# Context prefetch and PSUM-bank hand-off waits in a hand-synchronised gated cross-attention and MoE block

A Trainium2 kernel in raw Bass, reviewed for correctness before it was run.

## The reference

~~~python
import numpy as np
import jax
import jax.numpy as jnp
def _softmax(x, axis=-1):
    return jax.nn.softmax(x, axis=axis)
def _gelu(x):
    return jax.nn.gelu(x, approximate=True)
def _silu(x):
    return jax.nn.silu(x)
def _sigmoid(x):
    return jax.nn.sigmoid(x)
def _layernorm(x, axis=-1, eps=1e-05):
    m = jnp.mean(x, axis=axis, keepdims=True)
    v = jnp.var(x, axis=axis, keepdims=True)
    return (x - m) / jnp.sqrt(v + eps)
def _scatter_add(tgt, idx, src, axis=0):
    return tgt.at[idx].add(src)
def _segment_sum(src, seg, n):
    return jax.ops.segment_sum(src, seg, n)
kernel_name = 'mk_flamingo_gated_d1_seqx_r8_7691e2'
def setup_inputs(seed: int=0):
    np.random.seed(seed)
    _w = jnp.asarray
    def _rec_inputs():
        import jax
        import jax.numpy as jnp
        _rk = jax.random.key(seed)
        x = -0.0002928 + 1 * jax.random.normal(jax.random.fold_in(_rk, 1), (8, 56, 128), jnp.float32)
        _lenS = 56 - jax.random.randint(jax.random.fold_in(_rk, 7), (8,), 0, max(1, 56 // 4) + 1, jnp.int32)
        _lenS2 = 1500 - jax.random.randint(jax.random.fold_in(_rk, 8), (8,), 0, max(1, 1500 // 4) + 1, jnp.int32)
        _ctx_1024P = jax.random.normal(jax.random.fold_in(_rk, 11), (8, 16, 128), jnp.float32)
        _ctx_1024c = jax.random.dirichlet(jax.random.fold_in(_rk, 511), 0.3 * jnp.ones((16,), jnp.float32), (8, 1500))
        _ctx_1024t = jnp.einsum('bsk,bkd->bsd', _ctx_1024c, _ctx_1024P)
        _ctx_1024t = _ctx_1024t * jax.lax.rsqrt(jnp.mean(jnp.square(_ctx_1024t)) + 1e-12) * 0.953939
        ctx_1024 = 2.81802e-05 + 1.00001 * (_ctx_1024t + 0.3 * jax.random.normal(jax.random.fold_in(_rk, 611), (8, 1500, 128), jnp.float32))
        _g = jax.random.normal(jax.random.fold_in(_rk, 9001), (2, 1), jnp.float32)
        _g = jnp.sign(_g) * jnp.maximum(jnp.abs(_g), 1.0) + (_g == 0) * 1.0
        g_xattn = _g[0]
        g_ffn = _g[1]
        return (x, ctx_1024, g_xattn, g_ffn)
    x, ctx_1024, g_xattn, g_ffn = _rec_inputs()
    def _L0_xattn_setup():
        import jax, jax.numpy as jnp
        import numpy as np
        D_MODEL = 128
        N_HEADS = 16
        HEAD_DIM = D_MODEL // N_HEADS
        key = jax.random.key(seed)
        k1, k2, k3, k4, k5, k6 = jax.random.split(key, 6)
        B, T_q, T_kv = (4, 128, 512)
        s = 1.0 / np.sqrt(D_MODEL)
        return {'query': jax.random.normal(k1, (B, T_q, D_MODEL), dtype=jnp.float32), 'kv_source': jax.random.normal(k2, (B, T_kv, D_MODEL), dtype=jnp.float32), 'w_q': jax.random.normal(k3, (D_MODEL, D_MODEL), dtype=jnp.float32) * s, 'w_k': jax.random.normal(k4, (D_MODEL, D_MODEL), dtype=jnp.float32) * s, 'w_v': jax.random.normal(k5, (D_MODEL, D_MODEL), dtype=jnp.float32) * s, 'w_o': jax.random.normal(k6, (D_MODEL, D_MODEL), dtype=jnp.float32) * s}
    _L0_xattn_all = _L0_xattn_setup()
    _L0_xattn_in = {k: v for k, v in _L0_xattn_all.items() if k in ('w_q', 'w_k', 'w_v', 'w_o')}
    del _L0_xattn_all
    def _L0_ffn_setup():
        import jax, jax.numpy as jnp
        import numpy as np
        H = 128
        F = 512
        E = 8
        TOP_K = 2
        B, S = (1, 256)
        key = jax.random.key(seed)
        k0, k1, k2, k3 = jax.random.split(key, 4)
        hidden_states = jax.random.normal(k0, (B, S, H), dtype=jnp.float32)
        gate_w = jax.random.normal(k1, (E, H), dtype=jnp.float32) * 0.02
        gate_up_w = jax.random.normal(k2, (E, 2 * F, H), dtype=jnp.float32) * 0.02
        down_w = jax.random.normal(k3, (E, H, F), dtype=jnp.float32) * 0.02
        return {'hidden_states': hidden_states, 'gate_w': gate_w, 'gate_up_w': gate_up_w, 'down_w': down_w}
    _L0_ffn_all = _L0_ffn_setup()
    _L0_ffn_in = {k: v for k, v in _L0_ffn_all.items() if k in ('gate_w', 'gate_up_w', 'down_w')}
    del _L0_ffn_all
    return {'x': x, 'ctx_1024': ctx_1024, 'g_xattn': g_xattn, 'g_ffn': g_ffn, 'L0_xattn_w_q': _L0_xattn_in['w_q'], 'L0_xattn_w_k': _L0_xattn_in['w_k'], 'L0_xattn_w_v': _L0_xattn_in['w_v'], 'L0_xattn_w_o': _L0_xattn_in['w_o'], 'L0_ffn_gate_w': _L0_ffn_in['gate_w'], 'L0_ffn_gate_up_w': _L0_ffn_in['gate_up_w'], 'L0_ffn_down_w': _L0_ffn_in['down_w']}
def reference(x, ctx_1024, g_xattn, g_ffn, L0_xattn_w_q, L0_xattn_w_k, L0_xattn_w_v, L0_xattn_w_o, L0_ffn_gate_w, L0_ffn_gate_up_w, L0_ffn_down_w):
    import jax
    import jax.numpy as jnp
    def _L0_xattn_ref(query, kv_source, w_q, w_k, w_v, w_o):
        import jax, jax.numpy as jnp
        import numpy as np
        D_MODEL = 128
        N_HEADS = 16
        HEAD_DIM = D_MODEL // N_HEADS
        B, T_q, _ = query.shape
        T_kv = kv_source.shape[1]
        q = (query @ w_q.T).reshape(B, T_q, N_HEADS, HEAD_DIM)
        k = (kv_source @ w_k.T).reshape(B, T_kv, N_HEADS, HEAD_DIM)
        v = (kv_source @ w_v.T).reshape(B, T_kv, N_HEADS, HEAD_DIM)
        scale = HEAD_DIM ** (-0.5)
        attn = jax.nn.softmax(jnp.einsum('bqhd,bkhd->bhqk', q, k) * scale, axis=-1)
        out = jnp.einsum('bhqk,bkhd->bqhd', attn, v).reshape(B, T_q, D_MODEL)
        return out @ w_o.T
    def _L0_ffn_ref(hidden_states, gate_w, gate_up_w, down_w):
        import jax, jax.numpy as jnp
        import numpy as np
        H = 128
        F = 512
        E = 8
        TOP_K = 2
        B, S = (1, 256)
        b, s, h = hidden_states.shape
        x = hidden_states.reshape(-1, h)
        router_logits = x @ gate_w.T
        probs = jax.nn.softmax(router_logits.astype(jnp.float32), axis=-1)
        topw, sel = jax.lax.top_k(probs, TOP_K)
        topw = topw / jnp.sum(topw, axis=-1, keepdims=True)
        topw = topw.astype(x.dtype)
        combine = jnp.sum(jax.nn.one_hot(sel, E, dtype=x.dtype) * topw[..., None], axis=1)
        gu = jnp.einsum('th,efh->etf', x, gate_up_w)
        gate, up = (gu[..., :F], gu[..., F:])
        hact = up * jax.nn.gelu(gate, approximate=False)
        expert_out = jnp.einsum('etf,ehf->eth', hact, down_w)
        out = jnp.einsum('eth,te->th', expert_out, combine)
        return out.reshape(b, s, h)
    x = x + jnp.tanh(g_xattn[0]) * _L0_xattn_ref(_layernorm(x, axis=-1), ctx_1024, L0_xattn_w_q, L0_xattn_w_k, L0_xattn_w_v, L0_xattn_w_o)
    x = x + jnp.tanh(g_ffn[0]) * _L0_ffn_ref(_layernorm(x, axis=-1), L0_ffn_gate_w, L0_ffn_gate_up_w, L0_ffn_down_w)
    return x
_drawn_inputs = setup_inputs
def setup_inputs(seed=0):
    import zlib
    import numpy as np
    out = dict(_drawn_inputs(seed))
    spreads = {}
    factors = {'L0_ffn_gate_w': 8.0, 'L0_ffn_gate_up_w': 7.562, 'L0_ffn_down_w': 7.538}
    for name, (base, spread) in spreads.items():
        noise = np.random.default_rng([zlib.crc32(name.encode()), seed]).standard_normal(out[name].shape)
        drawn = base * np.exp(spread * noise) if base else spread * noise
        out[name] = jnp.asarray(drawn.astype(out[name].dtype))
    for name, factor in factors.items():
        out[name] = (out[name] * factor).astype(out[name].dtype)
    return out
~~~

## The kernel before

This version deadlocked:

~~~text
DeadlockException: Deadlock detected!
simulate(): machine quiescent with 7 timeline(s) still parked — deadlock:
  core 0 I-129: parked on SemWait { wait: SyncWait { sync_type: semaphore, id: 127, ant_name: Some("k_low_saved"), wait_mode: sem_ge_reg, wait_value: None, wait_reg: Some("SP_tmp_106") }, receive_overhead_ns: 0 }
  core 0 I-1805: parked on SemWait { wait: SyncWait { sync_type: semaphore, id: 105, ant_name: Some("ctx_loaded0"), wait_mode: sem_ge_reg, wait_value: None, wait_reg: Some("PE_tmp_1798") }, receive_overhead_ns: 12 }
  core 0 I-3147: parked on SemWait { wait: SyncWait { sync_type: semaphore, id: 131, ant_name: Some("scores_done"), wait_mode: sem_ge_reg, wait_value: None, wait_reg: Some("Pool_tmp_346") }, receive_overhead_ns: 8 }
  core 0 I-472: parked on SemWait { wait: SyncWait { sync_type: semaphore, id: 125, ant_name: Some("k_done"), wait_mode: sem_ge_reg, wait_value: None, wait_reg: Some("Activation_tmp_464") }, receive_overhead_ns: 8 }
  core 0 I-474: parked on DeviceAcquire { device: Engine { engine: Activation, component: WAIT_STAGE }, role: OTHER, parts: DeviceParts { mask: 65535, mode: 0 } }
  core 0 I-966: parked on SemWait { wait: SyncWait { sync_type: semaphore, id: 134, ant_name: Some("max_done"), wait_mode: sem_ge_reg, wait_value: None, wait_reg: Some("DVE_tmp_963") }, receive_overhead_ns: 7 }
  core 0 I-968: parked on DeviceAcquire { device: Engine { engine: DVE, component: WAIT_STAGE }, role: OTHER, parts: DeviceParts { mask: 65535, mode: 0 } }
[cut]
~~~

~~~python
from contextlib import ExitStack
import concourse.bass as bass
from concourse import mybir
B, TQ, D = 8, 56, 128
TK = 1500
H, HD = 16, 8
E, F = 8, 512
EPS = 1e-5
SCALE = HD ** -0.5
TOK = B * TQ
NR = 4
RT = TOK // NR
KT = -(-TK // 128)
LAST = TK - 128 * (KT - 1)
KPAD = 128 * KT
HK = KPAD // 2
HALF = [(0, HK), (HK, TK - HK)]
G, GC = 4, 4 * TQ
NP, PC = 8, 2 * TQ
SC = H * TQ
VP = 17
VW = VP * (NP - 1) + 32
MR = 96
KR = 112
MOVES = 16 * 12
NCH = 4
FT = F // 128
def chunk(n):
    start, size = HALF[n // 2]
    return start + (n % 2) * (size // 2), size // 2
def flamingo_block(nc, x, ctxT, g_attn, g_ffn, wqT, wkT, wvT, woT, gwT, guT, dnT, out):
    f32, f32r = mybir.dt.float32, mybir.dt.float32r
    ALU, ACT, AX = mybir.AluOpType, mybir.ActivationFunctionType, mybir.AxisListType
    with ExitStack() as stack:
        def sb(name, shape, dt=f32):
            return stack.enter_context(nc.sbuf_tensor(name, shape, dt))
        def pb(name, shape):
            return stack.enter_context(nc.psum_tensor(name, shape, f32))
        def sem(name):
            return stack.enter_context(nc.semaphore(name))
        kx = sb("kx", [128, 2, G, KPAD], f32r)
        qx = sb("qx", [128, 2, G, GC], f32r)
        qx_all = sb("qx_all", [MR, B, SC])
        k_high = sb("k_high", [128, KPAD], f32r)
        k_low = sb("k_low", [128, KPAD], f32r)
        ctx_sb = sb("ctx_sb", [128, 2, KPAD])
        v_sb = sb("v_sb", [128, 2, KT, VW])
        probs = sb("probs", [128, 2, SC])
        o_sb = sb("o_sb", [128, 2 * PC])
        o_norm = sb("o_norm", [128, NR, 4, 2, TQ])
        inv_den = sb("inv_den", [128, 2 * PC])
        part_max = sb("part_max", [PC, NP, NCH])
        neg_max = sb("neg_max", [PC, NP])
        neg_max_parts = sb("neg_max_parts", [PC, 2, NP], f32r)
        wq_sb, wk_sb, wv_sb = sb("wq_sb", [D, D]), sb("wk_sb", [D, D]), sb("wv_sb", [D, D])
        wo_sb = sb("wo_sb", [128, 4, D])
        gw_sb = sb("gw_sb", [D, E])
        gu_sb = sb("gu_sb", [D, E, 2 * F])
        dn_sb = sb("dn_sb", [128, E, FT, D])
        x_sb = sb("x_sb", [RT, NR, D])
        xn = sb("xn", [RT, NR, D])
        xnT = sb("xnT", [D, TOK])
        q_high = sb("q_high", [D, TOK], f32r)
        q_low = sb("q_low", [D, TOK], f32r)
        x1 = sb("x1", [RT, NR, D])
        stats = sb("stats", [RT, NR, 6])
        mean_var = sb("mean_var", [RT, NR, 2])
        var_eps = sb("var_eps", [RT, NR])
        rstd = sb("rstd", [RT, NR])
        minus_half = sb("minus_half", [RT, NR])
        gates = sb("gates", [128, 2])
        tanh_g = sb("tanh_g", [128, 2])
        ident = sb("ident", [128, 128])
        head_mask3 = sb("head_mask3", [128, G, 4])
        head_mask = sb("head_mask", [128, 4])
        den_sel = sb("den_sel", [128, 128])
        row_mask = sb("row_mask", [16, NP])
        expert_sel = sb("expert_sel", [16, E, 128], f32r)
        before = sb("before", [RT, E, E])
        logits = sb("logits", [RT, NR, E])
        row8 = sb("row8", [RT, 4, NR])
        pr = sb("pr", [RT, NR, E])
        rank = sb("rank", [RT, NR, E])
        comb = sb("comb", [RT, NR, E])
        comb_parts = sb("comb_parts", [RT, NR, 2, E], f32r)
        combT = q_high[0:16, :]
        out_sb = xn
        qd_high = probs[:, :, :].rearrange("p a c -> p (a c)")
        qd_low = o_norm[:, :, :, :, :].rearrange("p r s b c -> p (r s b c)")
        greater = ctx_sb[0:RT, 0, 0:NR * E * E].rearrange("t (r e j) -> t r e j", r=NR, e=E)
        equal = ctx_sb[0:RT, 1, 0:NR * E * E].rearrange("t (r e j) -> t r e j", r=NR, e=E)
        gelu_sb = probs[:, 0, :].rearrange("p (a t) -> p a t", a=2)
        hact = probs[:, 1, :].rearrange("p (a t) -> p a t", a=2)
        x_expert = qd_low[:, 0:2 * TOK].rearrange("p (a t) -> p a t", a=2)
        yT = qd_low[:, 2 * TOK:3 * TOK]
        score_ps = pb("score_ps", [128, 2, 2, 512])
        max_ps = pb("max_ps", [128, 2, 512])
        o_ps = pb("o_ps", [128, 512])
        misc_ps = pb("misc_ps", [128, 512])
        x_loaded, w_loaded, wo_loaded, ffn_loaded, g_loaded = map(sem, ("x_loaded", "w_loaded", "wo_loaded", "ffn_loaded", "g_loaded"))
        ctx_loaded = [sem("ctx_loaded0"), sem("ctx_loaded1")]
        kx_loaded = [[sem(f"kx_loaded{p}{h}") for h in range(2)] for p in range(2)]
        qx_moved = sem("qx_moved")
        consts, cleared, wo_cleared, pool_step = map(sem, ("consts", "cleared", "wo_cleared", "pool_step"))
        var_ready, rstd_ready, xn_ready, xT_done, xT_saved = map(sem, ("var_ready", "rstd_ready", "xn_ready", "xT_done", "xT_saved"))
        q_done, q_high_saved, q_low_saved, qd_ready = map(sem, ("q_done", "q_high_saved", "q_low_saved", "qd_ready"))
        k_done, k_high_saved, k_low_saved = map(sem, ("k_done", "k_high_saved", "k_low_saved"))
        v_done, v_saved = map(sem, ("v_done", "v_saved"))
        qx_ready = sem("qx_ready")
        scores_done, exp_done, pv_done = map(sem, ("scores_done", "exp_done", "pv_done"))
        max_done, max_taken = map(sem, ("max_done", "max_taken"))
        nm_step, nmT_done, nm_rows = map(sem, ("nm_step", "nmT_done", "nm_rows"))
        o_saved, den_done, den_taken, o_norm_ready = map(sem, ("o_saved", "den_done", "den_taken", "o_norm_ready"))
        ln_step, tanh_ready = map(sem, ("ln_step", "tanh_ready"))
        wo_done, x1_ready = map(sem, ("wo_done", "x1_ready"))
        logits_done, logits_exp, router_step, comb_ready = map(sem, ("logits_done", "logits_exp", "router_step", "comb_ready"))
        combT_done, combT_saved = map(sem, ("combT_done", "combT_saved"))
        bc_done, xe_ready = map(sem, ("bc_done", "xe_ready"))
        gate_done, up_done, gelu_ready, hact_ready, down_done = map(sem, ("gate_done", "up_done", "gelu_ready", "hact_ready", "down_done"))
        y_saved, yT_done, out_ready, stored = map(sem, ("y_saved", "yT_done", "out_ready", "stored"))
        block = stack.enter_context(nc.Block())
        def bc(ap, shape):
            return ap.to_broadcast(shape)
        def nxt(i, par, k):
            return i + (par + k) // 2, (par + k) % 2
        def batch(i, par):
            return 2 * i + par
        def counts(eng, *values):
            for v in values:
                if not isinstance(v, int):
                    eng.lower_val(v)
            return values
        @block.sync
        def _(sp):
            def move_keys(i, par, half):
                start, size = HALF[half]
                for row, part in ((0, k_high), (1, k_low), (2, k_high)):
                    for g in range(G):
                        sp.dma_start(kx[32 * row:32 * row + 32, par, g, start:start + size].bitcast(f32),
                                     part[32 * g:32 * g + 32, start:start + size].bitcast(f32)
                                     ).then_inc(kx_loaded[par][half], 16)
            sp.dma_start(x_sb[:, :, :], x).then_inc(x_loaded, 16)
            sp.dma_start(wk_sb[:, :], wkT).then_inc(w_loaded, 16)
            sp.dma_start(ctx_sb[:, 0, 0:TK], ctxT[0]).then_inc(ctx_loaded[0], 16)
            sp.dma_start(ctx_sb[:, 1, 0:TK], ctxT[1]).then_inc(ctx_loaded[1], 16)
            for half in range(2):
                sp.wait_ge(k_low_saved, 2 * half + 2)
                move_keys(0, 0, half)
            sp.wait_ge(k_low_saved, NCH + 2)
            move_keys(0, 1, 0)
            def body(i, par, ctx_next=True, keys_next=True):
                b = batch(i, par)
                i1, par1 = nxt(i, par, 1)
                split_2, split_1, left_2, left_1, taken = counts(
                    sp, NCH * (b + 2), NCH * (b + 2) + 2, KT * b, KT * b + KT // 2, 3 * (b + 2))
                sp.wait_ge(k_low_saved, split_2)
                sp.wait_ge(scores_done, left_2)
                move_keys(i1, par1, 1)
                if keys_next:
                    sp.wait_ge(k_low_saved, split_1)
                    sp.wait_ge(scores_done, left_1)
                    move_keys(i + 1, par, 0)
                if ctx_next:
                    sp.wait_ge(v_done, taken)
                    sp.dma_start(ctx_sb[:, par1, 0:TK], ctxT[b + 3]).then_inc(ctx_loaded[par1], 16)
            with sp.Fori(0, 2) as i:
                body(i, 0)
                body(i, 1)
            body(2, 0)
            body(2, 1, ctx_next=False)
            body(3, 0, ctx_next=False, keys_next=False)
            sp.wait_ge(out_ready, NR)
            sp.dma_start(out, out_sb[:, :, :]).then_inc(stored, 16)
            sp.wait_ge(stored, 16)
        @block.gpsimd
        def _(pool):
            steps = [0]
            def serial(ins):
                steps[0] += 1
                ins.then_inc(pool_step, 1)
                pool.wait_ge(pool_step, steps[0])
            serial(nc.gpsimd.memset(minus_half[:, :], -0.5))
            serial(nc.gpsimd.memset(ident[:, :], 0.0))
            serial(nc.gpsimd.affine_select(out=ident[:, :], in_=ident[:, :], compare_op=ALU.not_equal, fill=1.0,
                                           base=0, pattern=[[-1, 128]], channel_multiplier=1))
            serial(nc.gpsimd.memset(head_mask3[:, :, :], 1.0))
            serial(nc.gpsimd.affine_select(out=head_mask3[:, :, :], in_=head_mask3[:, :, :], compare_op=ALU.is_ge,
                                           fill=0.0, base=0, pattern=[[-32, G], [-HD, 4]], channel_multiplier=1))
            serial(nc.gpsimd.affine_select(out=head_mask3[:, :, :], in_=head_mask3[:, :, :], compare_op=ALU.is_ge,
                                           fill=0.0, base=HD - 1, pattern=[[32, G], [HD, 4]], channel_multiplier=-1))
            serial(nc.gpsimd.memset(row_mask[:, :], 0.0))
            for r in (0, NP):
                serial(nc.gpsimd.affine_select(out=row_mask[:, :], in_=row_mask[:, :], compare_op=ALU.not_equal,
                                               fill=1.0, base=-r, pattern=[[-1, NP]], channel_multiplier=1))
            serial(nc.gpsimd.memset(den_sel[:, :], 0.0))
            sel = den_sel[:, :].rearrange("k (j m) -> k j m", j=4)
            serial(nc.gpsimd.affine_select(out=sel, in_=sel, compare_op=ALU.not_equal, fill=1.0,
                                           base=-16, pattern=[[-32, 4], [0, 32]], channel_multiplier=1))
            serial(nc.gpsimd.memset(before[:, :, :], 1.0))
            nc.gpsimd.affine_select(out=before[:, :, :], in_=before[:, :, :], compare_op=ALU.is_ge, fill=0.0,
                                    base=-1, pattern=[[1, E], [-1, E]], channel_multiplier=0).then_inc(consts, 1)
            pool.wait_ge(consts, 1)
            pool.wait_ge(var_ready, 1)
            nc.gpsimd.tensor_tensor(rstd[:, :], var_eps[:, :], minus_half[:, :], ALU.pow).then_inc(rstd_ready, 1)
            pool.wait_ge(wo_cleared, 1)
            for s in range(2):
                for i in range(2):
                    for j in range(4):
                        h = 2 * (4 * s + j) + i
                        r = 32 * j + HD * i
                        pool.dma_start(wo_sb[r:r + HD, 2 * s + i, :], woT[HD * h:HD * h + HD, :]).then_inc(wo_loaded, 16)
            def stage(b, par):
                nc.gpsimd.tensor_copy(qx[0:MR, par, :, :],
                                      qx_all[:, b, :].rearrange("p (g c) -> p g c", g=G)).then_inc(qx_ready, 1)
            pool.wait_ge(rstd_ready, 1)
            pool.wait_ge(qx_moved, MOVES)
            stage(0, 0)
            pool.wait_ge(qx_ready, 1)
            stage(1, 1)
            def body(i, par):
                b = batch(i, par)
                staged, left = counts(pool, b + 2, KT * (b + 1))
                pool.wait_ge(qx_ready, staged)
                pool.wait_ge(scores_done, left)
                stage(b + 2, par)
            with pool.Fori(0, B // 2 - 1) as i:
                body(i, 0)
                body(i, 1)
            pool.wait_ge(qx_ready, B)
            pool.wait_ge(var_ready, 2)
            nc.gpsimd.tensor_tensor(rstd[:, :], var_eps[:, :], minus_half[:, :], ALU.pow).then_inc(rstd_ready, 1)
        @block.scalar
        def _(act):
            act.dma_start(wq_sb[:, :], wqT).then_inc(w_loaded, 16)
            act.dma_start(wv_sb[:, :], wvT).then_inc(w_loaded, 16)
            act.dma_start(gates[:, 0:1], g_attn.partition_broadcast(128)).then_inc(g_loaded, 16)
            act.dma_start(gates[:, 1:2], g_ffn.partition_broadcast(128)).then_inc(g_loaded, 16)
            act.wait_ge(g_loaded, 32)
            nc.scalar.activation(tanh_g[:, :], gates[:, :], ACT.Tanh).then_inc(tanh_ready, 1)
            def k_copy(b, n, bank, moved=None, move_count=0):
                start, size = chunk(n)
                projected, move_count = counts(act, NCH * b + n + 1, move_count)
                if moved is not None:
                    act.wait_ge(moved, move_count)
                act.wait_ge(k_done, projected)
                nc.scalar.activation(k_high[:, start:start + size], bank[:, 0:size], ACT.Copy).then_inc(k_high_saved, 1)
            def v_copy(b, par, n):
                act.wait_ge(v_done, 3 * b + n + 1)
                dst = v_sb[:, par, 4 * n:4 * n + 4, 0:VP * NP].rearrange("k t (p c) -> k t p c", p=NP)[:, :, :, 0:16]
                src = misc_ps[:, :].rearrange("k (t p c) -> k t p c", t=4, p=NP)
                nc.scalar.activation(dst, src, ACT.Copy).then_inc(v_saved, 1)
            def exp_tile(b, t):
                act.wait_ge(scores_done, KT * b + t + 1)
                m = 128 if t < KT - 1 else LAST
                nc.scalar.activation(probs[0:m, t % 2, :].rearrange("k (a c) -> k a c", a=2),
                                     score_ps[0:m, t % 2, :, 0:SC // 2], ACT.Exp, scale=SCALE).then_inc(exp_done, 1)
            for n in range(NCH):
                k_copy(0, n, score_ps[:, n // 2, n % 2, :])
            act.wait_ge(xT_done, 1)
            nc.scalar.activation(xnT[:, :], misc_ps[:, 0:TOK], ACT.Copy).then_inc(xT_saved, 1)
            act.wait_ge(q_done, 1)
            nc.scalar.activation(q_high[:, :], max_ps[:, 0, 0:TOK], ACT.Copy).then_inc(q_high_saved, 1)
            act.wait_ge(qd_ready, 2)
            for row, part in ((0, qd_high), (1, qd_high), (2, qd_low)):
                for g in range(G):
                    src = part[32 * g:32 * g + 32, :].rearrange("p (b c) -> p b c", b=B)
                    act.dma_start(qx_all[32 * row:32 * row + 32, :, GC * g:GC * g + GC], src).then_inc(qx_moved, 16)
            act.dma_start(gw_sb[:, :], gwT).then_inc(ffn_loaded, 16)
            act.dma_start(gu_sb[:, :, :], guT).then_inc(ffn_loaded, 16)
            act.dma_start(dn_sb[:, :, :, :], dnT).then_inc(ffn_loaded, 16)
            for n in range(NCH):
                k_copy(1, n, score_ps[:, n // 2, n % 2, :], kx_loaded[0][n // 2] if n % 2 == 0 else None, MOVES)
            act.wait_ge(cleared, 1)
            for n in range(3):
                v_copy(0, 0, n)
            act.wait_ge(qx_moved, MOVES)
            exp_tile(0, 0)
            def body(i, par, keys_next=True, next_batch=True):
                b = batch(i, par)
                i1, par1 = nxt(i, par, 1)
                for t in range(KT):
                    if t < KT - 1:
                        exp_tile(b, t + 1)
                    elif next_batch:
                        exp_tile(b + 1, 0)
                    if next_batch and t in V_STEPS:
                        v_copy(b + 1, par1, V_STEPS.index(t))
                    if t == KT - 1:
                        complete, normalised = counts(act, b + 1, b)
                        act.wait_ge(pv_done, complete)
                        act.wait_ge(o_norm_ready, normalised)
                        nc.scalar.activation(o_sb[:, :], o_ps[:, 0:2 * PC], ACT.Copy).then_inc(o_saved, 1)
                    if keys_next and t in K_STEPS:
                        n = K_STEPS.index(t)
                        moved = kx_loaded[par1][n // 2] if n % 2 == 0 else None
                        k_copy(b + 2, n, misc_ps, moved, MOVES * (i1 + 1))
            with act.Fori(0, B // 2 - 1) as i:
                body(i, 0)
                body(i, 1)
            body(3, 0, keys_next=False)
            body(3, 1, keys_next=False, next_batch=False)
            act.wait_ge(xT_done, 2)
            nc.scalar.activation(xnT[:, :], misc_ps[:, 0:TOK], ACT.Copy).then_inc(xT_saved, 1)
            act.wait_ge(router_step, 2)
            nc.scalar.activation(pr[:, :, :], logits[:, :, :], ACT.Exp).then_inc(logits_exp, 1)
            act.wait_ge(combT_done, 1)
            nc.scalar.activation(combT, max_ps[0:16, 1, 0:TOK], ACT.Copy).then_inc(combT_saved, 1)
            for n in range(E * FT):
                act.wait_ge(gate_done, n + 1)
                if n >= 2:
                    act.wait_ge(hact_ready, n - 1)
                nc.scalar.activation(gelu_sb[:, n % 2, :], score_ps[:, n % 2, 0, 0:TOK], ACT.Gelu).then_inc(gelu_ready, 1)
            act.wait_ge(down_done, E * FT)
            nc.scalar.activation(yT, o_ps[:, 0:TOK], ACT.Copy).then_inc(y_saved, 1)
        @block.vector
        def _(dve):
            nc.vector.memset(wo_sb[:, :, :], 0.0).then_inc(wo_cleared, 1)
            ln = [0]
            def layer_norm(src, turn):
                for r in range(NR):
                    nc.vector.bn_stats(stats[:, r, :], src[:, r, :]).then_inc(ln_step, 1)
                    ln[0] += 1
                dve.wait_ge(ln_step, ln[0])
                for r in range(NR):
                    nc.vector.bn_aggr(mean_var[:, r, :], stats[:, r, :]).then_inc(ln_step, 1)
                    ln[0] += 1
                dve.wait_ge(ln_step, ln[0])
                nc.vector.tensor_scalar(var_eps[:, :], mean_var[:, :, 1], EPS, None, ALU.add).then_inc(var_ready, 1)
                dve.wait_ge(rstd_ready, turn)
                for r in range(NR):
                    nc.vector.tensor_scalar(xn[:, r, :], src[:, r, :], mean_var[:, r, 0:1], rstd[:, r:r + 1],
                                            ALU.subtract, ALU.mult).then_inc(xn_ready, 1)
            def k_rest(b, n, bank, moved=None, move_count=0):
                start, size = chunk(n)
                high, move_count = counts(dve, NCH * b + n + 1, move_count)
                if moved is not None:
                    dve.wait_ge(moved, move_count)
                dve.wait_ge(k_high_saved, high)
                nc.vector.tensor_tensor(k_low[:, start:start + size], bank[:, 0:size],
                                        k_high[:, start:start + size].bitcast(f32), ALU.subtract
                                        ).then_inc(k_low_saved, 1)
            def take_max(b, n):
                half, p, c = n // 16, (n // 2) % NP, n % 2
                size = chunk(2 * half + c)[1]
                dve.wait_ge(max_done, 4 * NP * b + n + 1)
                nc.vector.reduce_max(part_max[:, p, 2 * half + c:2 * half + c + 1], max_ps[0:PC, n % 2, 0:size],
                                     AX.X).then_inc(max_taken, 1)
            def negate_max(b):
                dve.wait_ge(max_taken, 4 * NP * (b + 1))
                nc.vector.tensor_reduce(neg_max[:, :], part_max[:, :, :], AX.X, ALU.max, negate=True).then_inc(nm_step, 1)
                dve.wait_ge(nm_step, 3 * b + 1)
                nc.vector.tensor_copy(neg_max_parts[:, 0, :], neg_max[:, :]).then_inc(nm_step, 1)
                dve.wait_ge(nm_step, 3 * b + 2)
                nc.vector.tensor_tensor(neg_max_parts[:, 1, :], neg_max[:, :], neg_max_parts[:, 0, :].bitcast(f32),
                                        ALU.subtract).then_inc(nm_step, 1)
            def max_rows(b, par):
                dve.wait_ge(nmT_done, b + 1)
                dst = qx[MR:KR, par, :, :].rearrange("r g (p c) -> r (g p) c", p=2)
                nc.vector.tensor_tensor(dst, bc(misc_ps[0:16, 0:PC].unsqueeze(1), [16, NP, PC]),
                                        bc(row_mask[:, :].unsqueeze(2), [16, NP, PC]), ALU.mult).then_inc(nm_rows, 1)
            nc.vector.memset(ctx_sb[:, :, TK:KPAD], 0.0)
            dve.wait_ge(x_loaded, 16)
            layer_norm(x_sb, 1)
            for n in range(NCH):
                k_rest(0, n, score_ps[:, n // 2, n % 2, :])
            nc.vector.memset(kx[MR:128, :, :, :].bitcast(f32), 1.0)
            nc.vector.memset(v_sb[:, :, :, :], 1.0).then_inc(cleared, 1)
            dve.wait_ge(consts, 1)
            nc.vector.tensor_reduce(head_mask[:, :], head_mask3[:, :, :].rearrange("p g h -> p h g"), AX.X,
                                    ALU.add).then_inc(ln_step, 1)
            ln[0] += 1
            nc.vector.tensor_copy(expert_sel[:, :, :], bc(row_mask[:, :].unsqueeze(2), [16, E, 128]))
            dve.wait_ge(q_high_saved, 1)
            nc.vector.tensor_tensor(q_low[:, :], max_ps[:, 0, 0:TOK], q_high[:, :].bitcast(f32),
                                    ALU.subtract).then_inc(q_low_saved, 1)
            dve.wait_ge(ln_step, ln[0])
            dve.wait_ge(q_low_saved, 1)
            for part, dst in ((q_high, qd_high), (q_low, qd_low)):
                dst = dst.rearrange("p (b h c) -> p b h c", b=B, h=4)
                src = part[:, :].bitcast(f32).rearrange("p (b c) -> p b c", b=B).unsqueeze(2)
                mask = head_mask[:, :].unsqueeze(1).unsqueeze(3)
                nc.vector.tensor_tensor(dst, bc(src, [128, B, 4, TQ]), bc(mask, [128, B, 4, TQ]),
                                        ALU.mult).then_inc(qd_ready, 1)
            for n in range(NCH):
                k_rest(1, n, score_ps[:, n // 2, n % 2, :], kx_loaded[0][n // 2] if n % 2 == 0 else None, MOVES)
            for n in range(4 * NP):
                take_max(0, n)
            negate_max(0)
            max_rows(0, 0)
            def body(i, par, keys_next=True, next_batch=True):
                b = batch(i, par)
                i1, par1 = nxt(i, par, 1)
                for t in range(KT):
                    for n in (MAX_STEPS[t] if next_batch else ()):
                        take_max(b + 1, n)
                    if next_batch and t == NM_STEP - 1:
                        negate_max(b + 1)
                    if next_batch and t == NM_STEP:
                        max_rows(b + 1, par1)
                    if keys_next and t in K_STEPS:
                        n = K_STEPS.index(t)
                        moved = kx_loaded[par1][n // 2] if n % 2 == 0 else None
                        k_rest(b + 2, n, misc_ps, moved, MOVES * (i1 + 1))
                dve.wait_ge(den_done, b + 1)
                nc.vector.reciprocal(inv_den[:, :], max_ps[:, 1, 0:2 * PC]).then_inc(den_taken, 1)
                dve.wait_ge(den_taken, b + 1)
                four = "p (s c) -> p s c"
                nc.vector.tensor_tensor(o_norm[:, i, :, par, :], o_sb[:, :].rearrange(four, s=4),
                                        inv_den[:, :].rearrange(four, s=4), ALU.mult).then_inc(o_norm_ready, 1)
            with dve.Fori(0, B // 2 - 1) as i:
                body(i, 0)
                body(i, 1)
            body(3, 0, keys_next=False)
            body(3, 1, keys_next=False, next_batch=False)
            dve.wait_ge(tanh_ready, 1)
            for r in range(NR):
                dve.wait_ge(wo_done, r + 1)
                nc.vector.scalar_tensor_tensor(x1[:, r, :], score_ps[0:RT, r // 2, r % 2, 0:D], tanh_g[0:RT, 0:1],
                                               x_sb[:, r, :], ALU.mult, ALU.add).then_inc(x1_ready, 1)
            dve.wait_ge(x1_ready, NR)
            layer_norm(x1, 2)
            steps = [0]
            def serial(ins):
                steps[0] += 1
                ins.then_inc(router_step, 1)
                dve.wait_ge(router_step, steps[0])
            dve.wait_ge(logits_done, NR)
            raw = max_ps[0:RT, 0, 0:NR * E].rearrange("t (r e) -> t r e", r=NR)
            big = [RT, NR, E]
            serial(nc.vector.reduce_max(row8[:, 0, :], raw, AX.X))
            serial(nc.vector.tensor_tensor(logits[:, :, :], raw, bc(row8[:, 0, :].unsqueeze(2), big), ALU.subtract))
            dve.wait_ge(logits_exp, 1)
            serial(nc.vector.tensor_reduce(row8[:, 1, :], pr[:, :, :], AX.X, ALU.add))
            serial(nc.vector.reciprocal(row8[:, 2, :], row8[:, 1, :]))
            serial(nc.vector.tensor_tensor(pr[:, :, :], pr[:, :, :], bc(row8[:, 2, :].unsqueeze(2), big), ALU.mult))
            cube = [RT, NR, E, E]
            other, own = bc(pr[:, :, :].unsqueeze(2), cube), bc(pr[:, :, :].unsqueeze(3), cube)
            serial(nc.vector.tensor_tensor(equal, other, own, ALU.is_equal))
            serial(nc.vector.tensor_tensor(greater, other, own, ALU.is_gt))
            serial(nc.vector.tensor_tensor(equal, equal, bc(before[:, :, :].unsqueeze(1), cube),
                                           ALU.mult))
            serial(nc.vector.tensor_tensor(greater, greater, equal, ALU.add))
            serial(nc.vector.tensor_reduce(rank[:, :, :], greater, AX.X, ALU.add))
            serial(nc.vector.scalar_tensor_tensor(comb[:, :, :], rank[:, :, :], 1.5, pr[:, :, :], ALU.is_lt, ALU.mult))
            serial(nc.vector.tensor_reduce(row8[:, 3, :], comb[:, :, :], AX.X, ALU.add))
            serial(nc.vector.reciprocal(row8[:, 1, :], row8[:, 3, :]))
            serial(nc.vector.tensor_tensor(comb[:, :, :], comb[:, :, :], bc(row8[:, 1, :].unsqueeze(2), big), ALU.mult))
            serial(nc.vector.tensor_copy(comb_parts[:, :, 0, :], comb[:, :, :]))
            nc.vector.tensor_tensor(comb_parts[:, :, 1, :], comb[:, :, :], comb_parts[:, :, 0, :].bitcast(f32),
                                    ALU.subtract).then_inc(comb_ready, 1)
            dve.wait_ge(xT_saved, 2)
            def scale_tokens(e):
                dve.wait_ge(bc_done, e + 1)
                nc.vector.tensor_tensor(x_expert[:, e % 2, :], max_ps[:, e % 2, 0:TOK], xnT[:, :], ALU.mult
                                        ).then_inc(xe_ready, 1)
            scale_tokens(0)
            for n in range(E * FT):
                if n % FT == 0 and n // FT + 1 < E:
                    scale_tokens(n // FT + 1)
                dve.wait_ge(gelu_ready, n + 1)
                dve.wait_ge(up_done, n + 1)
                if n >= 2:
                    dve.wait_ge(down_done, n - 1)
                nc.vector.tensor_tensor(hact[:, n % 2, :], score_ps[:, n % 2, 1, 0:TOK], gelu_sb[:, n % 2, :],
                                        ALU.mult).then_inc(hact_ready, 1)
            for r in range(NR):
                dve.wait_ge(yT_done, r + 1)
                nc.vector.scalar_tensor_tensor(out_sb[:, r, :], score_ps[0:RT, r // 2, r % 2, 0:D], tanh_g[0:RT, 1:2],
                                               x1[:, r, :], ALU.mult, ALU.add).then_inc(out_ready, 1)
        @block.tensor
        def _(pe):
            def k_project(b, par, n, bank):
                start, size = chunk(n)
                nc.tensor.matmul(bank[:, 0:size], wk_sb[:, :], ctx_sb[:, par, start:start + size],
                                 start=True, stop=True).then_inc(k_done, 1)
            def v_project(par, n):
                for k in range(4):
                    t = 4 * n + k
                    last = nc.tensor.matmul(misc_ps[:, 128 * k:128 * k + 128], ctx_sb[:, par, 128 * t:128 * t + 128],
                                            wv_sb[:, :], start=True, stop=True)
                last.then_inc(v_done, 1)
            def scores(par, t, g0):
                m = 128 if t < KT - 1 else LAST
                for g in (g0, g0 + 1):
                    last = nc.tensor.matmul(score_ps[0:m, t % 2, g // 2, GC * (g % 2):GC * (g % 2) + GC],
                                            kx[0:KR, par, g, 128 * t:128 * t + m], qx[0:KR, par, g, :],
                                            start=True, stop=True)
                if g0 == 2:
                    last.then_inc(scores_done, 1)
            def max_scores(b, par, n):
                half, p, c = n // 16, (n // 2) % NP, n % 2
                start, size = chunk(2 * half + c)
                if n >= 2 or not (isinstance(b, int) and b == 0):
                    pe.wait_ge(max_taken, 4 * NP * b + n - 1)
                nc.tensor.matmul(max_ps[0:PC, n % 2, 0:size], qx[0:MR, par, p // 2, PC * (p % 2):PC * (p % 2) + PC],
                                 kx[0:MR, par, p // 2, start:start + size], start=True, stop=True
                                 ).then_inc(max_done, 1)
            def attend(par, t, s):
                m = 128 if t < KT - 1 else LAST
                for j in range(4):
                    p = 4 * s + j
                    last = nc.tensor.matmul(o_ps[32 * j:32 * j + 32, PC * s:PC * s + PC],
                                            v_sb[0:m, par, t, VP * p:VP * p + 32],
                                            probs[0:m, t % 2, PC * p:PC * p + PC],
                                            start=(t == 0 and s == 0), stop=(t == KT - 1), skip_group_check=True)
                return last
            def transpose_max(ready):
                pe.wait_ge(nm_step, ready)
                nc.tensor.matmul(misc_ps[0:16, 0:PC], neg_max_parts[:, :, :].bitcast(f32).rearrange("t a p -> t (a p)"),
                                 ident[0:PC, 0:PC], start=True, stop=True).then_inc(nmT_done, 1)
            pe.wait_ge(w_loaded, 48)
            pe.wait_ge(ctx_loaded[0], 16)
            for n in range(NCH):
                k_project(0, 0, n, score_ps[:, n // 2, n % 2, :])
            pe.wait_ge(consts, 1)
            for r in range(NR):
                pe.wait_ge(xn_ready, r + 1)
                last = nc.tensor.matmul(misc_ps[:, RT * r:RT * r + RT], xn[:, r, :], ident[0:RT, 0:RT],
                                        start=True, stop=True)
            last.then_inc(xT_done, 1)
            pe.wait_ge(xT_saved, 1)
            nc.tensor.matmul(max_ps[:, 0, 0:TOK], wq_sb[:, :], xnT[:, :], start=True, stop=True).then_inc(q_done, 1)
            pe.wait_ge(ctx_loaded[1], 16)
            for n in range(NCH):
                pe.wait_ge(k_low_saved, n + 1)
                k_project(1, 1, n, score_ps[:, n // 2, n % 2, :])
            pe.wait_ge(cleared, 1)
            for n in range(3):
                if n:
                    pe.wait_ge(v_saved, n)
                v_project(0, n)
            pe.wait_ge(q_low_saved, 1)
            pe.wait_ge(qx_ready, 1)
            for n in range(4 * NP):
                if n % 16 == 0:
                    pe.wait_ge(kx_loaded[0][n // 16], MOVES)
                max_scores(0, 0, n)
            pe.wait_ge(v_saved, 3)
            transpose_max(3)
            pe.wait_ge(nm_rows, 1)
            pe.wait_ge(k_low_saved, 2 * NCH)
            scores(0, 0, 0)
            scores(0, 0, 2)
            def body(i, par, keys_next=True, next_batch=True):
                b = batch(i, par)
                i1, par1 = nxt(i, par, 1)
                for t in range(KT):
                    chunks = list(MAX_STEPS[t]) if next_batch else []
                    def one_chunk():
                        if chunks:
                            n = chunks.pop(0)
                            moved, _ = counts(pe, MOVES * (i1 + 1), 4 * NP * (b + 1) + n - 1)
                            if n == 0:
                                staged, spread = counts(pe, b + 2, b)
                                pe.wait_ge(qx_ready, staged)
                                pe.wait_ge(den_taken, spread)
                            if n % 16 == 0:
                                pe.wait_ge(kx_loaded[par1][n // 16], moved)
                            max_scores(b + 1, par1, n)
                    if t == KT - 1 and next_batch:
                        pe.wait_ge(nm_rows, b + 2)
                    for g0 in (0, 2):
                        if t < KT - 1:
                            scores(par, t + 1, g0)
                        elif next_batch:
                            scores(par1, 0, g0)
                        one_chunk()
                    if next_batch and t in V_STEPS:
                        n = V_STEPS.index(t)
                        if n == 0:
                            rows, split = counts(pe, b + 1, NCH * (b + 2))
                            pe.wait_ge(nm_rows, rows)
                            pe.wait_ge(k_low_saved, split)
                        elif keys_next:
                            pe.wait_ge(k_low_saved, NCH * (b + 2) + 2 * n - 1)
                        else:
                            pe.wait_ge(v_saved, 3 * (b + 1) + n)
                        v_project(par1, n)
                    if keys_next and t in K_STEPS and t < KT - 1:
                        n = K_STEPS.index(t)
                        loaded, taken = counts(pe, 16 * (i + 2), 3 * (b + 1) + n + 1)
                        if n == 0:
                            pe.wait_ge(ctx_loaded[par], loaded)
                        pe.wait_ge(v_saved, taken)
                        k_project(b + 2, par, n, misc_ps)
                    if next_batch and t == NM_STEP:
                        split, stored_v, ready = counts(pe, NCH * (b + 2) + 3, 3 * (b + 2), 3 * (b + 2))
                        if keys_next:
                            pe.wait_ge(k_low_saved, split)
                        else:
                            pe.wait_ge(v_saved, stored_v)
                        transpose_max(ready)
                    weights, saved = counts(pe, KT * b + t + 1, b)
                    pe.wait_ge(exp_done, weights)
                    if t == 0:
                        pe.wait_ge(o_saved, saved)
                    attend(par, t, 0)
                    one_chunk()
                    last = attend(par, t, 1)
                    if t == KT - 1:
                        last.then_inc(pv_done, 1)
                    while chunks:
                        one_chunk()
                if keys_next:
                    pe.wait_ge(nm_rows, b + 2)
                    k_project(b + 2, par, NCH - 1, misc_ps)
                saved, taken = counts(pe, b + 1, 4 * NP * (b + 2))
                pe.wait_ge(o_saved, saved)
                if next_batch:
                    pe.wait_ge(max_taken, taken)
                nc.tensor.matmul(max_ps[:, 1, 0:2 * PC], den_sel[:, :], o_sb[:, :], start=True, stop=True
                                 ).then_inc(den_done, 1)
            with pe.Fori(0, B // 2 - 1) as i:
                body(i, 0)
                body(i, 1)
            body(3, 0, keys_next=False)
            body(3, 1, keys_next=False, next_batch=False)
            pe.wait_ge(wo_loaded, 16 * H)
            pe.wait_ge(exp_done, KT * B)
            pe.wait_ge(o_norm_ready, B)
            for r in range(NR):
                for s in range(2):
                    for i in range(2):
                        last = nc.tensor.matmul(score_ps[0:RT, r // 2, r % 2, 0:D], o_norm[:, r, 2 * s + i, :, :].rearrange("p b c -> p (b c)"),
                                                wo_sb[:, 2 * s + i, :], start=(s + i == 0), stop=(s + i == 2))
                last.then_inc(wo_done, 1)
            for r in range(NR):
                pe.wait_ge(xn_ready, NR + r + 1)
                last = nc.tensor.matmul(misc_ps[:, RT * r:RT * r + RT], xn[:, r, :], ident[0:RT, 0:RT],
                                        start=True, stop=True)
            last.then_inc(xT_done, 1)
            pe.wait_ge(xT_saved, 2)
            pe.wait_ge(ffn_loaded, 48)
            for r in range(NR):
                nc.tensor.matmul(max_ps[0:RT, 0, E * r:E * r + E], xnT[:, RT * r:RT * r + RT], gw_sb[:, :],
                                 start=True, stop=True).then_inc(logits_done, 1)
            def gate(n):
                e, j = n // FT, n % FT
                if n >= 2:
                    pe.wait_ge(gelu_ready, n - 1)
                nc.tensor.matmul(score_ps[:, n % 2, 0, 0:TOK], gu_sb[:, e, 128 * j:128 * j + 128], xnT[:, :],
                                 start=True, stop=True).then_inc(gate_done, 1)
            def up(n):
                e, j = n // FT, n % FT
                pe.wait_ge(xe_ready, e + 1)
                if n >= 2:
                    pe.wait_ge(hact_ready, n - 1)
                nc.tensor.matmul(score_ps[:, n % 2, 1, 0:TOK], gu_sb[:, e, F + 128 * j:F + 128 * j + 128],
                                 x_expert[:, e % 2, :], start=True, stop=True).then_inc(up_done, 1)
            def spread_weight(e):
                if e >= 2:
                    pe.wait_ge(xe_ready, e - 1)
                nc.tensor.matmul(max_ps[:, e % 2, 0:TOK], expert_sel[:, e, :], combT, start=True, stop=True
                                 ).then_inc(bc_done, 1)
            def down(n):
                pe.wait_ge(hact_ready, n + 1)
                nc.tensor.matmul(o_ps[:, 0:TOK], dn_sb[:, n // FT, n % FT, :], hact[:, n % 2, :],
                                 start=(n == 0), stop=(n == E * FT - 1)).then_inc(down_done, 1)
            gate(0)
            gate(1)
            pe.wait_ge(comb_ready, 1)
            for r in range(NR):
                last = nc.tensor.matmul(max_ps[0:16, 1, RT * r:RT * r + RT],
                                        comb_parts[:, r, :, :].bitcast(f32).rearrange("t a e -> t (a e)"),
                                        ident[0:RT, 0:RT], start=True, stop=True)
            last.then_inc(combT_done, 1)
            pe.wait_ge(combT_saved, 1)
            spread_weight(0)
            spread_weight(1)
            for n in range(E * FT):
                up(n)
                if n + 2 < E * FT:
                    gate(n + 2)
                if n >= 1:
                    down(n - 1)
                if n % FT == FT - 1 and n // FT + 2 < E:
                    spread_weight(n // FT + 2)
            down(E * FT - 1)
            pe.wait_ge(y_saved, 1)
            for r in range(NR):
                nc.tensor.matmul(score_ps[0:RT, r // 2, r % 2, 0:D], yT[:, RT * r:RT * r + RT], ident[:, :],
                                 start=True, stop=True).then_inc(yT_done, 1)
V_STEPS = [0, 3, 6]
K_STEPS = [2, 4, 7, 11]
NM_STEP = 10
MAX_STEPS = [range(4 * t, 4 * t + 4) for t in range(4)] + [()] + [range(4 * t, 4 * t + 4) for t in range(4, 8)] + [(), (), ()]
def kernel(x, ctx_1024, g_xattn, g_ffn, L0_xattn_w_q, L0_xattn_w_k, L0_xattn_w_v, L0_xattn_w_o,
           L0_ffn_gate_w, L0_ffn_gate_up_w, L0_ffn_down_w):
    import numpy as np
    import concourse.bacc as bacc
    from concourse.bass_utils import run_bass_kernel_spmd
    layout = np.ascontiguousarray
    arrays = {
        "x": layout(np.asarray(x).reshape(NR, RT, D).transpose(1, 0, 2)),
        "ctxT": layout(np.asarray(ctx_1024).transpose(0, 2, 1)),
        "g_attn": np.asarray(g_xattn),
        "g_ffn": np.asarray(g_ffn),
        "wqT": layout(np.asarray(L0_xattn_w_q).T),
        "wkT": layout(np.asarray(L0_xattn_w_k).T),
        "wvT": layout(np.asarray(L0_xattn_w_v).T),
        "woT": layout(np.asarray(L0_xattn_w_o).T),
        "gwT": layout(np.asarray(L0_ffn_gate_w).T),
        "guT": layout(np.asarray(L0_ffn_gate_up_w).transpose(2, 0, 1)),
        "dnT": layout(np.asarray(L0_ffn_down_w).reshape(E, D, FT, 128).transpose(3, 0, 2, 1)),
    }
    nc = bacc.Bacc("TRN2", target_bir_lowering=False, num_devices=1)
    f32 = mybir.dt.float32
    args = [nc.dram_tensor(f"in_{n}", a.shape, f32, kind="ExternalInput").ap() for n, a in arrays.items()]
    result = nc.dram_tensor("out_0", (RT, NR, D), f32, kind="ExternalOutput").ap()
    flamingo_block(nc, *args, result)
    ran = run_bass_kernel_spmd(nc, [{f"in_{n}": a for n, a in arrays.items()}], core_ids=[0])
    return ran.results[0]["out_0"].transpose(1, 0, 2).reshape(B, TQ, D)
~~~

## The change

The kernel runs layer norm, 16-head cross-attention over 1500 context tokens and a top-2 mixture of experts for eight batches, with every engine synchronised by hand. While one batch attends, the key and value projections and the row maxima of later batches are prepared in two-slot buffers. The change issues the load of the third batch's context once the first batch's value projection has released its slot. It also restates the wait before each later value projection, so that it names the key chunk that last used the shared PSUM bank.

~~~diff
--- before.py
+++ after.py
@@ -147,8 +147,10 @@
                 sp.wait_ge(k_low_saved, 2 * half + 2)
                 move_keys(0, 0, half)
             sp.wait_ge(k_low_saved, NCH + 2)
             move_keys(0, 1, 0)
+            sp.wait_ge(v_done, 3)
+            sp.dma_start(ctx_sb[:, 0, 0:TK], ctxT[2]).then_inc(ctx_loaded[0], 16)
             def body(i, par, ctx_next=True, keys_next=True):
                 b = batch(i, par)
                 i1, par1 = nxt(i, par, 1)
                 split_2, split_1, left_2, left_1, taken = counts(
@@ -571,9 +573,9 @@
                             rows, split = counts(pe, b + 1, NCH * (b + 2))
                             pe.wait_ge(nm_rows, rows)
                             pe.wait_ge(k_low_saved, split)
                         elif keys_next:
-                            pe.wait_ge(k_low_saved, NCH * (b + 2) + 2 * n - 1)
+                            pe.wait_ge(k_low_saved, NCH * (b + 2) + n)
                         else:
                             pe.wait_ge(v_saved, 3 * (b + 1) + n)
                         v_project(par1, n)
                     if keys_next and t in K_STEPS and t < KT - 1:
~~~

## The check

The check is the build for the chip, then a run in the instruction-level simulator with its race detector on. The run must end, and the outputs must be finite and agree with the reference within bounds. The ways it can end:

A. it passes
B. a data race: two accesses to the same memory (SBUF, PSUM or DRAM) that nothing orders, a PSUM bank conflict among them
C. a semaphore race: a wait that different increments can meet, or an increment or clear that is not ordered with a wait and can change what the wait sees
D. deadlock or hang: instructions wait on each other for ever, whether the build finds the cycle, the simulator stops, or the run times out
E. NaN or inf turns up in an output or on the way
F. wrong values: finite, but they differ from the reference by more than the check allows
G. a read of memory that was never written or still holds another tile's data, or an access out of bounds
H. the build refuses the kernel: no space, an operand or instruction that the hardware rules do not allow, or a check of the builder such as low-precision accumulation
I. the chip stops the program with an error

## The review, before the run

**Context slots (riskiest, changed).** `k_project(b + 2, par, 0, ...)` waits for `ctx_loaded[par]` at `16 * (i + 2)`.
- For b=0 that is 32 on slot 0, and the old code issued only one load there before the loop.
- The new DMA of `ctxT[2]` supplies the second 16. The bodies load `ctxT[b + 3]` for b=0..4, which is batches 3 to 7, so no batch is missed or loaded twice.
- Overwriting slot 0 is guarded by `sp.wait_ge(v_done, 3)`. The PE projects batch 0's keys before its values, so all readers have finished.
- The DMA writes columns 0:1500 and leaves the zero pad alone.
- The added SP wait closes no cycle. The value projections themselves wait only for `cleared` and `v_saved`. Of SP's key moves, ACT's `k_copy(1, n)` needs only `kx_loaded[0]`, which SP has already issued.

**`misc_ps` (changed wait).** The order within a body is v0 (t=0), k0 (2), v1 (3), k1 (4), v2 (6), k2 (7), transpose (10), k3 (after the loop).
- v1 needs k0 drained, `4(b+2)+1`. v2 needs k1 drained, `4(b+2)+2`. The new `+ n` gives exactly these.
- The old value for n=2 was +3, which is k2. The PE projects k2 only after v2, so that was a second deadlock.
- k0, k1 and k2 wait for `v_saved` 3(b+1)+1, +2 and +3. The transpose waits for k_low +3, k3 for `nm_rows` b+2, and the next v0 for `nm_rows` b+2 and all four key chunks.
- DVE subtracts after ACT copies (`k_high_saved`), so `k_low_saved` covers both readers.
- With `keys_next=False`, b=6 waits for `v_saved` 22, 23 and 24, and the total is 24.

**SP order against PE.** In body b, step 1 needs k_low 4(b+2), from the previous body. Step 2 needs 4(b+2)+2 (t=4) and scores 12b+6. Step 3 needs v_done 3(b+2) (t=6). PE needs half 1 of batch b+1 at t=5, and step 1 supplies it. Half 0 of batch b+2 and the context of batch b+3 are needed in later bodies. No cycle.

**`kx`, `k_high`, `k_low`.** Half 0 is replaced after tiles 0..5, which cover columns 0..767, exactly HK. Each half gets 12 DMAs × 16 = 192 = `MOVES`. ACT and DVE wait for that total before they overwrite the single `k_high` and `k_low`.

**`max_ps`.** Chunk n waits for `max_taken` at 32b+n-1, so its bank is drained. The denominator uses bank 1 after `max_taken` 32(b+2), and the next chunk 0 waits for `den_taken`. Body 7 has no such wait, but its `o_saved` 8 implies `o_norm_ready` 7, which implies `den_taken` 7.

**`score_ps`, `probs`, `o_ps`.** PE waits for exp(t-1) before scores(t+1). ACT's wait for scores(t+1) implies attend(t-1) has finished. In `o_ps`, `start` at t=0, s=0 clears the bank's written-bits per 32-partition quadrant (the Trainium skill, "PSUM — Partial Sum Buffer"). The s=1 matmul therefore overwrites, and all 224 columns are written.

**`qx`, `v_sb`, `o_sb`.** Pool restages after 12(b+1) scores. Value copies follow PE's own order. `o_sb` waits for `o_norm_ready`.

**Uninitialised reads.** The last tile uses 92 rows and columns. Context padding is zero. `kx` rows 96..111 and the spare columns of `v_sb` are set to 1.0 before `cleared`.

**Tail.** `q_high`, `o_norm`, `probs`, `ctx_sb` and `xn` are reused only after their readers are done. The FFN waits trail by two slots consistently: `hact_ready` n-1, `down_done` n-1, and `xe_ready` e-1 before a bank is respread.

**Numerics.** Scores use high/low splits in three terms. The softmax shift cancels in the denominator. Top-2 ranking breaks ties by index, and a near-tie flip among 448 tokens is unlikely.

**Least trust.** Everything after step 2 of batch 0 lies beyond where the previous version stopped. Its values, and the quadrant-wise `start` in `attend`, get no support from that run.

A 80%, B 5%, C 2%, D 5%, E 1%, F 5%, G 1%, H 1%, I 0%.

Forecast: A.

## The result

The version passed the check.

## Why

**What the earlier run decides.** The previous version stopped with PE parked on `ctx_loaded0` through a register value. In code order, PE's preamble wait on that semaphore uses the constant 16. The register form is `pe.wait_ge(ctx_loaded[par], loaded)`, with `loaded` equal to `16 * (i + 2)`, so 32 at i=0, in step t=2 of `body(0, 0)`.

The next load into slot 0 came from SP's `body(0, 1)`. That lies after SP's wait in `body(0, 0)` for `split_1` = 4·2+2 = 10 on `k_low_saved`. PE waited for SP's later load, and SP waited for batch 2's keys, which PE projects only after its own wait. That load was also `ctxT[4]`, so batch 2's context was never loaded at all.

**The new load.** `ctxT[2]` is issued before SP's loop and brings `ctx_loaded[0]` to 32 without needing batch 2's keys. `sp.wait_ge(v_done, 3)` orders it after all three value projections of batch 0 and, by PE order, after its key projections.
- `v_done` reaches 3 with `cleared`, `v_saved` and ACT's earlier key copies. Of SP's transfers these need only the first loads and the moves of batch 0, which SP has already issued, so no new cycle arises.
- PE's wait for 16 is also past by then, so the second load cannot meet the first wait.
- With a wait for 2, the DMA could overwrite columns that the third projection still reads. Placed in `body(0, 0)` after `split_1`, the load would leave the cycle in place. Both variants are not run.

**The PSUM bank hand-off.** In a body with `keys_next`, `misc_ps` passes through v0, k0, v1, k1, v2, k2, the transposed maxima, then k3. `pe.wait_ge(k_low_saved, NCH * (b + 2) + n)` asks for k0 before v1 and k1 before v2. DVE subtracts only after `k_high_saved`, so this count covers the ACT reader too.
- The old `2 * n - 1` gave the same +1 for n=1, but +3 for n=2. That is k2, which PE projects at t=7, after v2 at t=6, so PE would have waited on itself.
- The earlier run stopped at t=2 and never reached that wait; this second fault rests on counting. A version with only the new load is not run.
- For n=1, asking for one less would let v1 overwrite k0 while it is still being read (not run).

**The steady state.** Body b loads `ctxT[b + 3]` after `v_done` 3(b+2), when the values of batch b+1 in that slot are projected. Bodies 0 to 4 load batches 3 to 7. Half 0 of `kx` is replaced after `scores_done` 12b+6: six tiles of 128 columns, exactly `HK` = 768. Half 1 is replaced after 12b, when the slot's old batch is complete. Each half collects 12·16 = 192 = `MOVES`.

**Other banks.** `max_ps` bank 1 goes to the denominator after `max_taken` 32(b+2) and returns after `den_taken`. From tile to tile, a `score_ps` slot is rewritten only after `exp_done` of the tile it held, two back. In `attend`, `start` at t=0, s=0 clears the written-bits of the bank for each quadrant, so the s=1 matmul overwrites.

**What stays open.** The pass shows that the whole program ends, with clean ordering and values within bounds. It does not show the numerical margin, nor which of the many other waits are needed.

## On a chip

The Trainium skill, "ScalarE: Activation LUTs", measures `exp` off by up to 165 ULP, and nothing shown gives the float32r accuracy. No chip run is shown, so the hand-made ordering of DMAs and PSUM banks is untested there.

## The review in hindsight

The forecast was right. Two counts decided it: "For b=0 that is 32 on slot 0, and the old code issued only one load there before the loop", and "The new `+ n` gives exactly these". The second went beyond the reported deadlock: it listed the users of `misc_ps` in PE order and found that the old value for n=2 named a chunk projected later. By that count, a fix of the reported stop alone would have stopped again at v2.

The review also checked that the added SP wait closes no cycle, by naming what `v_done` 3 needs.

One small gap remains. It did not say why the second increment on `ctx_loaded[0]` cannot meet PE's first wait for 16; the answer is that the `v_done` wait already implies that wait is over. The tail was closed in two summary sentences with few lines quoted.

## What to carry to other kernels

When a deadlock report traces back to one semaphore, mend that wait or its missing increment, and then trace every later wait: the run says nothing about code past the stop. For a bank shared by several producers, write its users in the engine's program order and check that each wait covers the last reader of the user just before and names nothing the same engine issues later. For a prefetch ring, count the preamble loads against the first trip's wait, and place a missing load after the last reader of its slot and before any wait that depends on its data.
